# A change to a kernel

A Trainium2 kernel in raw Bass. Each change is traced through the code before it is run; then its result is given, and at the end why.

## The inputs

The reference program's inputs, by name, type and shape:

~~~text
L0_attn_x: float32 [16, 1024, 256]
L0_attn_ln_gamma: float32 [256]
L0_attn_ln_beta: float32 [256]
L0_attn_Wq: float32 [256, 256]
L0_attn_bq: float32 [256]
L0_attn_Wk: float32 [256, 256]
L0_attn_bk: float32 [256]
L0_attn_Wv: float32 [256, 256]
L0_attn_bv: float32 [256]
L0_attn_Wo: float32 [256, 256]
L0_attn_bo: float32 [256]
L0_ffn_combine_weights: float32 [2048, 8]
L0_ffn_top_idx: int32 [512, 8]
L0_ffn_W1: float32 [8, 256, 1024]
L0_ffn_b1: float32 [8, 1024]
L0_ffn_W2: float32 [8, 1024, 256]
L0_ffn_b2: float32 [8, 256]
L0_c: float32 [16, 256]
L0_wmod: float32 [256, 1536]
~~~

## The kernel

This version passes the check below. Parts that the changes do not touch are left out, as marked.

~~~python
from contextlib import ExitStack
import concourse.bass as bass
import numpy as np
from concourse import mybir
F32 = mybir.dt.float32
BF16 = mybir.dt.bfloat16
I32 = mybir.dt.int32
U32 = mybir.dt.uint32
ALU = mybir.AluOpType
ACT = mybir.ActivationFunctionType
AX = mybir.AxisListType
P = 128
HEADS = 16
NG = 4
HG = HEADS // NG
DMA = 16
EPS = 1e-5
# ... lines 18 to 22 left out
def wait_apart(eng, sem, value):
    eng.wait_ge(sem, value)
    eng.nop(nofuse=True)
def reuse(eng, sem, value):
    if not isinstance(value, int) or value > 0:
        eng.wait_ge(sem, value)
def split3(eng, link, src, hi, rest, mid, lo):
    link(eng.tensor_copy(hi, src))
    link(eng.tensor_tensor(rest, src, hi, ALU.subtract))
    link(eng.tensor_copy(mid, rest))
    return eng.tensor_tensor(lo, rest, mid, ALU.subtract)
def build(nc, a, out):
    x = a["L0_attn_x"]
    B, L, D = x.shape
    DH = D // HEADS
    T = L // P
# ... lines 39 to 57 left out
    with ExitStack() as outer:
# ... lines 59 to 66 left out
        ps = outer.enter_context(nc.psum_tensor("ps", [P, 8, 512], F32))
# ... lines 68 to 72 left out
def phase0(nc, a, ps, ident, mask, rope, w_all, wo, bias3, ones3, mods_d, bias_d, out_bias_d, b2_d, tok_d):
    B, _, D = mods_d.shape
    KC = D // P
    E = tok_d.shape[1] - D
    T = rope.shape[1]
    scale = (D // HEADS) ** -0.5
    with ExitStack() as ctx:
        sb = lambda n, s, d: ctx.enter_context(nc.sbuf_tensor(n, s, d))
        sem = lambda n: ctx.enter_context(nc.semaphore(n))
# ... lines 82 to 139 left out
        def _(sp):
            for dst, src in loads:
                sp.dma_start(dst, src).then_inc(loaded, DMA)
            with nc.allow_non_contiguous_dma("one column per contraction chunk"):
                for dst, src in small:
                    sp.dma_start(dst, src).then_inc(loaded, DMA)
# ... lines 146 to 158 left out
        def _(act):
            act.wait_ge(loaded, LOADED)
            nc.scalar.activation(e[:, :], c[:, :], ACT.Exp, scale=-1.0).then_inc(exp_done, 1)
        @block.tensor
        def _(pe):
            pe.wait_ge(loaded, LOADED)
            pe.wait_ge(silu_done, 1)
            for k in range(KC):
                last = pe.transpose(ps[:, 0, k * B:(k + 1) * B], silu[:, k * P:(k + 1) * P], ident[0:B, 0:B])
            last.then_inc(silu_t_done, 1)
            pe.wait_ge(silu_t_copied, 1)
            for n in range(3):
                for k in range(KC):
                    last = pe.matmul(ps[0:B, 1 + n, :], silu_t[:, k, :], wmod[:, k, n * 512:(n + 1) * 512],
                                     start=(k == 0), stop=(k == KC - 1))
            last.then_inc(mod_done, 1)
            for bank, lo, hi in ((4, 0, 2 * D), (5, 2 * D, 3 * D)):
                for k in range(KC):
                    last = pe.matmul(ps[0:1, bank, 0:hi - lo], beta[:, k:k + 1], w_raw[:, k, lo:hi],
                                     start=(k == 0), stop=(k == KC - 1))
            last.then_inc(bias_done, 1)
        @block.vector
        def _(dve):
            n = [0]
            def link(ins):
                n[0] += 1
                ins.then_inc(chain, 1)
                dve.wait_ge(chain, n[0])
            dve.memset(ones3[:, :], 1.0)
            dve.wait_ge(loaded, LOADED)
            dve.wait_ge(exp_done, 1)
            link(dve.tensor_scalar(e[:, :], e[:, :], 1.0, None, ALU.add))
            link(dve.reciprocal(e[:, :], e[:, :]))
            dve.tensor_tensor(silu[:, :], c[:, :], e[:, :], ALU.mult).then_inc(silu_done, 1)
            for k in range(KC):
                dve.tensor_scalar(w_all[:, k, 0:D], w_raw[:, k, 0:D], gamma[:, k:k + 1], scale, ALU.mult, ALU.mult)
                dve.tensor_scalar(w_all[:, k, D:3 * D], w_raw[:, k, D:3 * D], gamma[:, k:k + 1], None, ALU.mult)
            dve.wait_ge(silu_t_done, 1)
            dve.tensor_copy(silu_t[:, :, :], ps[:, 0, 0:KC * B].rearrange("p (k b) -> p k b", k=KC)) \
               .then_inc(silu_t_copied, 1)
            dve.wait_ge(mod_done, 1)
            link(dve.tensor_copy(mod[:, :, :].rearrange("b m d -> b (m d)"),
                                 ps[0:B, 1:4, :].rearrange("b n d -> b (n d)")))
            gates = mod[:, 2:6:3, :]
            link(dve.tensor_scalar(sign[:, :, :], gates, 0.0, 2.0, ALU.is_ge, ALU.mult))
            link(dve.scalar_tensor_tensor(size[:, :, :], gates, -1.0, gates, ALU.mult, ALU.max))
            link(dve.tensor_scalar(size[:, :, :], size[:, :, :], 0.25, None, ALU.max))
            link(dve.scalar_tensor_tensor(rows[:, M_GA:M_GB + 1:M_GB - M_GA, :], sign[:, :, :], -1.0, size[:, :, :],
                                          ALU.add, ALU.mult))
            link(dve.tensor_copy(rows[:, M_SA, :], mod[:, 0, :]))
            link(dve.tensor_copy(rows[:, M_SB, :], mod[:, 3, :]))
            link(dve.tensor_scalar(rows[:, M_CA1, :], mod[:, 1, :], 1.0, None, ALU.add))
            link(dve.tensor_scalar(rows[:, M_CB1, :], mod[:, 4, :], 1.0, None, ALU.add))
            link(dve.tensor_tensor(rows[:, M_A2, :], rows[:, M_GA, :], rows[:, M_CA1, :], ALU.mult))
            link(dve.tensor_tensor(ob[:, :], mod[:, 0, :], bo[:, :], ALU.add))
            link(dve.tensor_tensor(ob[:, :], ob[:, :], rows[:, M_GA, :], ALU.mult))
            split3(dve, link, ob[:, :], ob3[:, 0, :], ob_rest[:, :], ob3[:, 1, :], ob3[:, 2, :]).then_inc(rows_done, 1)
            dve.wait_ge(bias_done, 1)
            link(dve.tensor_tensor(beff[:, 0:2 * D], ps[0:1, 4, 0:2 * D], brow[:, 0:2 * D], ALU.add))
            link(dve.tensor_tensor(beff[:, 2 * D:3 * D], ps[0:1, 5, 0:D], brow[:, 2 * D:3 * D], ALU.add))
            link(dve.tensor_scalar(beff[:, 0:D], beff[:, 0:D], scale, None, ALU.mult))
            split3(dve, link, beff[:, :], beff3[:, 0, :], beff_rest[:, :], beff3[:, 1, :], beff3[:, 2, :]) \
                .then_inc(rows_done, 1)
            split3(dve, link, b2row[:, :], b2p[:, 0, :], b2_rest[:, :], b2p[:, 1, :], b2p[:, 2, :]) \
                .then_inc(rows_done, 1)
def phase1(nc, x, ps, ident, rope, w_all, bias3, ones3, mods_d, resid_d, q_d, k_d, v_d):
    B, L, D = x.shape
    T = L // P
    KC = D // P
    QK = 2 * D
    NV = HG * 2 * (D // HEADS)
    STORES = 2 * 3 * NG
    PS_X, PS_QK, PS_V, PS_T = 0, 2, 4, 6
    with ExitStack() as ctx:
        sb = lambda n, s, d: ctx.enter_context(nc.sbuf_tensor(n, s, d))
        sem = lambda n: ctx.enter_context(nc.semaphore(n))
        pair = lambda n: (sem(n + "0"), sem(n + "1"))
        xin = sb("xin", [P, 2, T, D], F32)
        mods = sb("mods_b", [P, 2, 3, D], F32)
        h1 = sb("h1", [P, 2, T, D], F32)
# ... lines 239 to 245 stand in the diff
        rsh = sb("rsh", [P, 2, T], F32)
        sd = sb("sd", [P, 2, T], F32)
        eps = sb("eps", [P, 1], F32)
        nmx = sb("nmx", [P, 2, T], F32)
        x_t = sb("x_t", [P, 2, KC, P], F32)
        m1 = sb("m1", [P, 2, QK], F32)
        m2 = sb("m2", [P, 2, QK], F32)
        qr = sb("qr", [P, 2, QK], F32)
        rest = sb("rest", [P, 2, QK], F32)
# ... lines 255 to 261 stand in the diff
        ones_set = sem("p1_ones_set")
        statx = sem("p1_statx")
        h1_done = sem("p1_h1")
        h_mul = sem("p1_h_mul")
        h_done = sem("p1_h")
        r_mul = sem("p1_r_mul")
        r_done = sem("p1_r")
        xn_done = sem("p1_xn")
        xt_done, xt_copied = sem("p1_xt"), sem("p1_xt_copied")
        qk_done, v_done, v_copied = sem("p1_qk"), sem("p1_v"), sem("p1_v_copied")
        rope_mul, rope_done = sem("p1_rope_mul"), sem("p1_rope")
        qt_done, hi_done, rest_done = sem("p1_qt"), sem("p1_hi"), sem("p1_rest")
        mid_done, lo_done = sem("p1_mid"), sem("p1_lo")
        stage_stored, v_stored, r_stored = pair("p1_stage_stored"), pair("p1_v_stored"), pair("p1_r_stored")
        block = ctx.enter_context(nc.Block())
        def batch(it, n):
            return it * 2 + n, it + n // 2, n % 2
# ... lines 279 to 284 stand in the diff
            both(batch(0, 2), batch(0, 1))
            with eng.Fori(1, B // 2 - 1) as it:
# ... lines 287 to 294 stand in the diff
            def front(bt):
                b, half, p = bt
                reuse(sp, r_done, b * T - T)
                reuse(sp, h_done, b * T - T)
                sp.dma_start(xin[:, p], x[b].rearrange("(t p) d -> p t d", p=P)).then_inc(x_in[p], DMA)
                sp.dma_start(mods[:, p], mods_d[b, 0:3, :].partition_broadcast(P)) \
                  .then_inc(mod_in[p], DMA)
            def back(bt):
                b, half, p = bt
                sp.wait_ge(r_done, b * T + T)
                sp.dma_start(resid_d[b], res[:, p]).then_inc(r_stored[p], DMA)
                sp.wait_ge(v_copied, b * T + T)
                for g in range(NG):
                    sp.dma_start(v_d[b, g], v_st[:, p, g].rearrange("p t n -> p (t n)")).then_inc(v_stored[p], DMA)
                sp.wait_ge(mid_done, b * T + T)
                sp.wait_ge(lo_done, b * T + T)
                for which, dst in enumerate((q_d, k_d)):
                    for g in range(NG):
                        for part in range(3):
                            sp.dma_start(dst[b, g, part],
                                         stage[64 * (g % 2):64 * (g % 2) + 64, p, part, 2 * which + g // 2, :]) \
                              .then_inc(stage_stored[p], DMA)
            front(batch(0, 0))
            front(batch(0, 1))
            def two(it):
                front(batch(it, 2))
                back(batch(it, 0))
                front(batch(it, 3))
                back(batch(it, 1))
            two(0)
            with sp.Fori(1, B // 2 - 1) as it:
                two(it)
            back(batch(B // 2 - 1, 0))
            back(batch(B // 2 - 1, 1))
            for p in range(2):
                sp.wait_ge(r_stored[p], DMA * (B // 2))
                sp.wait_ge(v_stored[p], DMA * NG * (B // 2))
# ... lines 332 to 358 stand in the diff
                dve.reciprocal(rsh[:, p, :], sd[:, 1, :]).then_inc(rsh_done, 1)
                dve.wait_ge(rsh_done, b + 1)
                reuse(dve, xt_done, b * T - T)
                for t in range(T):
                    dve.tensor_scalar(xn[:, p, t, :], h[:, p, t, :], agh[:, p, t, 0:1], rsh[:, p, t:t + 1],
                                      ALU.subtract, ALU.mult).then_inc(xn_done, 1)
            def rotate(bt, t):
                b, half, p = bt
                s = t % 2
                dve.wait_ge(qk_done, b * T + t + 1)
                reuse(dve, rope_done, b * T + t - 1)
                view = lambda y: y.rearrange("p (x i e) -> p x i e", i=8, e=2)
                cs = rope[:, t, :].rearrange("p (s i e) -> p s i e", s=2, e=2)
                tab = lambda s_: cs[:, s_:s_ + 1].to_broadcast([P, 32, 8, 2])
                bank = ps[:, PS_QK + s, :]
                dve.tensor_tensor(view(m1[:, s, :]), view(bank), tab(0), ALU.mult)
                dve.tensor_tensor(view(m2[:, s, :]), view(bank), tab(1), ALU.mult).then_inc(rope_mul, 1)
                dve.wait_ge(rope_mul, b * T + t + 1)
                reuse(dve, qt_done, b * T + t - 1)
                src = lambda y: y[:, s, :].rearrange("p (a h i e) -> p a h i e", a=8, h=HG, e=2)
                dst = qr[:, s, :].rearrange("p (a i e h) -> p a h i e", a=8, h=HG, e=2)
                for e in range(2):
                    ins = dve.tensor_tensor(dst[:, :, :, :, e], src(m1)[:, :, :, :, e], src(m2)[:, :, :, :, 1 - e],
                                            ALU.add)
                ins.then_inc(rope_done, 1)
            def take_rest(bt, t):
                b, half, p = bt
                s = t % 2
                dve.wait_ge(hi_done, b * T + t + 1)
                reuse(dve, lo_done, b * T + t - 1)
# ... lines 389 to 422 stand in the diff
                    nc.scalar.activation(h1[:, p, t, :], xin[:, p, t, :], ACT.Identity, bias=nmx[:, p, t:t + 1],
                                         scale=rsx[:, p, t:t + 1]).then_inc(h1_done, 1)
            def copy_x(bt, t):
                b, half, p = bt
                act.wait_ge(xt_done, b * T + t + 1)
                reuse(act, v_done, b * T + t - 1)
                nc.scalar.copy(x_t[:, t % 2], ps[:, PS_X + t % 2, 0:D].rearrange("p (k n) -> p k n", k=KC)) \
                  .then_inc(xt_copied, 1)
            def copy_v(bt, t):
                b, half, p = bt
                act.wait_ge(v_done, b * T + t + 1)
                if t == 0:
                    reuse(act, v_stored[p], half * (DMA * NG))
                dst = v_st[:, p, :, t, :].rearrange("p g (h n) -> p g h n", h=HG)[:, :, :, 0:D // HEADS]
                nc.scalar.copy(dst, ps[:, PS_V + t % 2, 0:D].rearrange("p (g h n) -> p g h n", g=NG, h=HG)) \
                  .then_inc(v_copied, 1)
            def high(bt, t):
                b, half, p = bt
                act.wait_ge(qt_done, b * T + t + 1)
                if t == 0:
                    reuse(act, stage_stored[p], half * (DMA * STORES))
                nc.scalar.copy(stage[:, p, 0, :, t * P:(t + 1) * P],
                               ps[:, PS_T + t % 2, :].rearrange("p (a n) -> p a n", a=4)).then_inc(hi_done, 1)
            def middle(bt, t):
                b, half, p = bt
# ... lines 448 to 464 stand in the diff
                        high(bk, t - 1)
                    elif not first:
                        high(before(bk), T - 1)
                    if t >= 2:
# ... lines 469 to 477 stand in the diff
                middle(bk, T - 2)
                middle(bk, T - 1)
            run(act, alone, both, tail)
        @block.gpsimd
        def _(pool):
            def scaled(bt, t):
                b, half, p = bt
                if t == 0:
                    pool.wait_ge(mod_in[p], half * DMA + DMA)
                    reuse(pool, xn_done, b * T - T)
                pool.wait_ge(h1_done, b * T + t + 1)
                pool.tensor_tensor(h[:, p, t, :], h1[:, p, t, :], mods[:, p, M_CA1, :], ALU.mult).then_inc(h_mul, 1)
                pool.wait_ge(h_mul, b * T + t + 1)
                pool.tensor_tensor(h[:, p, t, :], h[:, p, t, :], mods[:, p, M_SA, :], ALU.add).then_inc(h_done, 1)
            def residual(bt, t):
                b, half, p = bt
                if t == 0:
                    reuse(pool, r_stored[p], half * DMA)
                pool.tensor_tensor(res[:, p, t, :], h1[:, p, t, :], mods[:, p, M_A2, :], ALU.mult).then_inc(r_mul, 1)
                pool.wait_ge(r_mul, b * T + t + 1)
                pool.tensor_tensor(res[:, p, t, :], res[:, p, t, :], xin[:, p, t, :], ALU.add).then_inc(r_done, 1)
            def low(bt, t):
                b, half, p = bt
                pool.wait_ge(mid_done, b * T + t + 1)
                pool.tensor_tensor(stage[:, p, 2, :, t * P:(t + 1) * P],
                                   rest[:, t % 2, :].rearrange("p (a n) -> p a n", a=4),
                                   stage[:, p, 1, :, t * P:(t + 1) * P], ALU.subtract).then_inc(lo_done, 1)
            def front(fr):
                for t in range(T):
# ... lines 507 to 513 stand in the diff
                    elif not first:
                        low(before(bk), T + t - 2)
                    if fr is not None:
                        for u in (2 * (t % 4), 2 * (t % 4) + 1):
                            (scaled if t < 4 else residual)(fr, u)
            def tail(bk):
                low(bk, T - 2)
                low(bk, T - 1)
            pool.memset(eps[:, :], EPS)
            pool.memset(v_st[:, :, :, :, :], 1.0).then_inc(ones_set, 1)
            run(pool, front, both, tail)
        @block.tensor
        def _(pe):
            def turn_x(bt, t):
                b, half, p = bt
                pe.wait_ge(xn_done, b * T + t + 1)
                reuse(pe, xt_copied, b * T + t - 1)
                for k in range(KC):
                    ins = pe.transpose(ps[:, PS_X + t % 2, k * P:(k + 1) * P], xn[:, p, t, k * P:(k + 1) * P], ident[:, :])
                ins.then_inc(xt_done, 1)
            def project(bt, t):
                b, half, p = bt
                pe.wait_ge(xt_copied, b * T + t + 1)
                reuse(pe, rope_mul, b * T + t - 1)
                for bank, lo, hi, done in ((PS_QK + t % 2, 0, QK, qk_done), (PS_V + t % 2, QK, 3 * D, v_done)):
                    if bank >= PS_V:
                        reuse(pe, v_copied, b * T + t - 1)
                    o = ps[:, bank, 0:hi - lo]
                    pe.matmul(o, ones3[:, :], bias3[:, lo:hi], start=True, stop=False)
                    for k in range(KC):
                        ins = pe.matmul(o, x_t[:, t % 2, k, :], w_all[:, k, lo:hi], start=False, stop=(k == KC - 1))
                    ins.then_inc(done, 1)
            def turn_qk(bt, t):
                b, half, p = bt
                pe.wait_ge(rope_done, b * T + t + 1)
                reuse(pe, rest_done, b * T + t - 1)
# ... lines 550 to 568 stand in the diff
    DH = q_d.shape[3] // HG
    ROWS = len(Q_TERMS) * DH
    AUG = ROWS + 3
    HALF = L // 2
    PIECES = []
    for c in range(2):
        block = lambda j, at: (j, at, max(j * P, c * HALF), (c + 1) * HALF - max(j * P, c * HALF))
        PIECES += [(c, [block(j, 0)]) for j in range(4 * c + 1)]
        PIECES += [(c, [block(4 * c + 1, 0), block(4 * c + 3, 384)]), (c, [block(4 * c + 2, 0)])]
    diag = lambda piece: piece[1][0][0] >= 4 * piece[0]
    width = lambda piece: sum(w for _, _, _, w in piece[1])
    HALF0 = sum(c == 0 for c, _ in PIECES)
    NPC = len(PIECES)
    NEXP = NPC * HG
    cut = lambda pieces: sum(len(p[1]) for p in pieces if diag(p))
    NSEL = cut(PIECES)
    LAG = 2
    WIDE, NARROW = [], []
    for h in range(HG):
        for i in range(T):
            if i >= 4:
                WIDE.append((h, i, 0, 512))
            w = (i % 4 + 1) * P
            (WIDE if w == 512 else NARROW).append((h, i, 512 * (i // 4), w))
    NCH = len(WIDE) + len(NARROW)
    CHUNKS, WITH = [], []
    for i in range(NPC):
        take = (i + 1) * NCH // NPC - i * NCH // NPC
        for kinds in ("n" * (take - 3), "w", "n", "w"):
            WITH.append(range(len(CHUNKS), len(CHUNKS) + len(kinds)))
            CHUNKS += [(NARROW if kind == "n" and NARROW else WIDE).pop(0) for kind in kinds]
    TURN = 6
    USERS = NCH + 1
    NLD = 9
    PS_B, PS_A, PS_O = 0, 3, 6
    BANKS = 3
    UNITS = NG
    AHEAD = 2
    RING = 5
    with ExitStack() as ctx:
        sb = lambda n, s, d: ctx.enter_context(nc.sbuf_tensor(n, s, d))
        sem = lambda n: ctx.enter_context(nc.semaphore(n))
        many = lambda n, k: [sem(f"{n}{i}") for i in range(k)]
        q = sb("q_rows", [P, UNITS, HG, L], BF16)
        k = sb("k_rows", [P, UNITS, HG, L], BF16)
        v = sb("v_rows", [P, UNITS, T, HG, 2 * DH], F32)
        prob = sb("prob", [P, RING, HG, 512], F32)
        junk = sb("junk", [P, BANKS, 512], BF16)
        mx = sb("mx", [P, 2, HG, T], F32)
        mx0 = sb("mx0", [P, 2, HG, 4], F32)
        m_rest = sb("m_rest", [HG * T, P], F32)
        m3 = sb("m3", [HG * T, 2, 3, P], BF16)
        o_sb = sb("o_sb", [P, 2, HALF], F32)
        qk_in, v_in, m_in = many("p2_qk_in", UNITS), many("p2_v_in", UNITS), many("p2_m_in", UNITS)
        ones_set = sem("p2_ones_set")
        a_ready, a_free = sem("p2_a_ready"), sem("p2_a_free")
        turned, turn_free = sem("p2_turned"), sem("p2_turn_free")
        max_done = sem("p2_max_done")
        m_chain = sem("p2_m_chain")
        m_parts, m_saved = sem("p2_m_parts"), sem("p2_m_saved")
        b_ready, exp_done, sel_done = sem("p2_b_ready"), sem("p2_exp"), sem("p2_sel")
        pv_done, o_copied = sem("p2_pv"), sem("p2_o_copied")
        o_stored = many("p2_o_stored", 2)
        block = ctx.enter_context(nc.Block())
        LAST = B - 1
        def unit(b, n):
            return b + n // NG, n % NG, b * NG + n
        def bank(g, n):
            return (n + g) % BANKS
        def earlier(u, g, n, per):
            return u * per + (n + 1 - BANKS if g or n else 0)
        assert NEXP % BANKS == 1 and USERS % BANKS == 1
        def chunk_bank(g, c):
            return PS_A + bank(g, c + (c >= TURN))
        def steps(eng, prologue, step, epilogue=lambda: None):
            prologue()
            for n in range(NG):
                step(unit(0, n), unit(0, n + AHEAD))
            with eng.Fori(1, LAST) as b:
                for n in range(NG):
# ... lines 649 to 653 left out
        def _(sp):
            def load(un):
                b, g, u = un
                row = lambda d, part, n: d[b, g, part:part + n].rearrange("s (d h) t -> (s d) h t", h=HG)
                for dst, src in (
# ... lines 659 to 661 left out
                ):
                    sp.dma_start(dst, src).then_inc(qk_in[g], DMA)
# ... lines 664 to 676 left out
            def step(un, ahead):
                b, g, u = un
                if ahead is not None:
# ... lines 680 to 685 left out
        def _(pool):
# ... lines 687 to 696 left out
            def prologue():
                for g in range(NG):
                    pool.memset(k[ROWS:P, g], 1.0).then_inc(ones_set, 1)
            steps(pool, prologue, step)
        @block.vector
        def _(dve):
            def chunk(un, c):
# ... lines 704 to 707 left out
                src = ps[:, at, 0:w]
                if i >= 4 and k0 == 0:
                    ins = dve.tensor_reduce(mx0[:, g % 2, h, i - 4:i - 3], src, AX.X, ALU.max)
                else:
                    ins = dve.tensor_tensor_reduce(junk[:, at - PS_A, 0:w], src, mask[:, 512 - w:512], 1.0, MASKED,
# ... lines 713 to 719 left out
            def negate(un, stage):
                b, g, u = un
                src = ps[0:HG * T, PS_A + bank((g + 1) % NG, TURN), 0:P]
                hi, mid, lo = (m3[:, g % 2, s, :] for s in range(3))
                if stage == 0:
                    dve.wait_ge(turned, u + 1)
                    reuse(dve, m_saved, u * DMA - DMA)
                    dve.tensor_scalar(hi, src, -1.0, None, ALU.mult).then_inc(m_chain, 1)
                elif stage == 1:
                    dve.wait_ge(m_chain, u * 2 + 1)
                    dve.scalar_tensor_tensor(m_rest[:, :], src, -1.0, hi, ALU.mult, ALU.subtract) \
                       .then_inc(turn_free, 1)
                elif stage == 2:
# ... lines 733 to 740 left out
            def whole(un, first=False):
                for c in range(NCH):
                    if c == 2 and not first:
                        finish(before(un))
                    if TURN <= c < TURN + 4 and not first:
                        negate(before(un), c - TURN)
                    chunk(un, c)
            def prologue():
                for n in range(AHEAD):
                    whole(unit(0, n), first=(n == 0))
            def step(un, ahead):
                if ahead is not None:
                    whole(ahead)
                elif un[1] == NG - AHEAD:
# ... lines 755 to 759 left out
        def _(act):
            def copy_out(un, c):
                b, g, u = un
                act.wait_ge(pv_done, u * NPC + (HALF0 if c == 0 else NPC))
                reuse(act, o_stored[c], u * DMA)
# ... lines 765 to 767 left out
            def exp(un, i):
                b, g, u = un
                w = width(PIECES[i])
                for h in range(HG):
                    n = i * HG + h
                    act.wait_ge(b_ready, u * NEXP + n + 1)
                    if h == 0:
                        reuse(act, pv_done, u * NPC + i + 1 - RING)
                    src = ps[:, PS_B + bank(g, n), 0:w]
                    nc.scalar.activation(prob[:, (g * NPC + i) % RING, h, 0:w], src, ACT.Exp).then_inc(exp_done, 1)
            def step(un, ahead, first=False):
                b, g, u = un
                for i in range(NPC):
                    exp(un, i)
                    if i == LAG and not first:
# ... lines 783 to 785 left out
            for n in range(NG):
                step(unit(0, n), None, first=(n == 0))
# ... lines 788 to 794 left out
        def _(pe):
            def scores_for_max(un, c):
# ... lines 797 to 801 left out
                if user - BANKS == TURN:
                    reuse(pe, turn_free, u)
                ahead_of = user - BANKS + 1 - (user - BANKS >= TURN)
                reuse(pe, a_free, u * NCH + (ahead_of if g or c else 0))
                pe.matmul(ps[:, chunk_bank(g, c), 0:w], q[0:ROWS, g, h, i * P:(i + 1) * P],
                          k[0:ROWS, g, h, k0:k0 + w], start=True, stop=True).then_inc(a_ready, 1)
            def turn_max(un, last=False):
                b, g, u = un
                pe.wait_ge(max_done, u + 1)
                pe.wait_ge(a_free, u * NCH + NCH + (0 if last else TURN - BANKS + 1))
                pe.transpose(ps[0:HG * T, PS_A + bank((g + 1) % NG, TURN), 0:P],
                             mx[:, g % 2].rearrange("p h t -> p (h t)"), ident[:, :]).then_inc(turned, 1)
            def scores_for_exp(un, i, h):
# ... lines 815 to 818 left out
                reuse(pe, exp_done, earlier(u, g, n, NEXP))
# ... lines 820 to 823 left out
            def weigh(un, i, part):
                b, g, u = un
                c, blocks = PIECES[i]
                if part == 0:
                    if i == 0:
                        pe.wait_ge(v_in[g], b * DMA + DMA)
                        reuse(pe, o_copied, u * 2 - 1)
                    if i == HALF0:
                        reuse(pe, o_copied, u * 2)
# ... lines 833 to 850 left out
            def prologue():
# ... lines 852 to 856 left out
                pe.wait_ge(ones_set, NG)
# ... lines 858 to 860 left out
            def step(un, ahead, first=False):
                b, g, u = un
                for i in range(NPC):
                    for h in range(HG):
                        scores_for_exp(un, i, h)
                        for c in WITH[i * HG + h] if ahead is not None else ():
# ... lines 867 to 869 left out
                        if ahead is None and g == NG - AHEAD and (i, h) == (1, 0):
                            turn_max(unit(LAST, NG - 1), last=True)
                        if h % 2 and i >= LAG:
                            weigh(un, i - LAG, h // 2)
                        elif h % 2 and not first:
                            weigh(before(un), NPC + i - LAG, h // 2)
            prologue()
            for n in range(NG):
                step(unit(0, n), unit(0, n + AHEAD), first=(n == 0))
# ... lines 879 to 886 left out
def phase3(nc, B, L, D, ps, ident, wo, ones3, mods_d, out_bias_d, resid_d, att_d, out):
    T = L // P
    KC = D // P
    DH = D // HEADS
    PS_A, PS_T, PS_C = 0, 2, 4
    with ExitStack() as ctx:
        sb = lambda n, s, d: ctx.enter_context(nc.sbuf_tensor(n, s, d))
        sem = lambda n: ctx.enter_context(nc.semaphore(n))
# ... lines 895 to 941 left out
        def _(dve):
            def work(b, half, p):
                dve.wait_ge(small_in[p], half * (2 * DMA) + 2 * DMA)
                reuse(dve, stored[p], half * DMA)
# ... lines 946 to 948 left out
                dve.wait_ge(res_in[p], half * DMA + DMA)
                for t in range(T + 2):
                    if t < T:
# ... lines 952 to 957 left out
                        reuse(dve, nt_done, b * T + t - 1)
# ... lines 959 to 968 left out
        def _(act):
            def work(b, half, p):
                for t in range(T):
                    act.wait_ge(nt_done, b * T + t + 1)
                    reuse(act, c_done, b * T + t - 1)
# ... lines 974 to 977 left out
        def _(pe):
            def work(b, half, p):
                pe.wait_ge(att_in[p], half * DMA + DMA)
                for t in range(T + 2):
                    s = t % 2
                    if t < T:
                        reuse(pe, norm_done, b * T + t - 1)
# ... lines 985 to 988 left out
                    if 1 <= t <= T:
                        r = t - 1
                        pe.wait_ge(norm_done, b * T + r + 1)
                        reuse(pe, nt_copied, b * T + r - 1)
# ... lines 993 to 996 left out
                    if t >= 2:
# ... lines 998 to 1001 left out
                        reuse(pe, x2_done, b * T + r - 1)
# ... lines 1003 to 1008 left out
def phase4(nc, a, SB, ps, ident, ones3, mods_d, b2_d, tok_d, out):
# ... lines 1010 to 1014 left out
    KC, CT, FT, NT = D // P, C // P, FF // P, SEL // P
    PER_B = NT // SB
    PS_X, PS_H, PS_Y, PS_S = 0, 2, 4, 6
    with ExitStack() as ctx:
        sb = lambda n, s, d: ctx.enter_context(nc.sbuf_tensor(n, s, d))
        sem = lambda n: ctx.enter_context(nc.semaphore(n))
# ... lines 1021 to 1024 left out
        st = sb("st4", [P, NT, 6], F32)
        ag = sb("ag4", [P, NT, 2], F32)
        eps = sb("eps4", [P, 1], F32)
# ... lines 1028 to 1044 left out
        loaded, x_in = sem("p4_loaded"), sem("p4_x_in")
# ... lines 1046 to 1048 left out
        xn_done, h_mul, v_mul, h_done, h_stored = sem("p4_xn"), sem("p4_h_mul"), sem("p4_v_mul"), sem("p4_h"), sem("p4_h_stored")
# ... lines 1050 to 1060 left out
        def _(sp):
            sp.dma_start(x2[:, :, :], out[0:SB].rearrange("b (t p) d -> p (b t) d", p=P)).then_inc(x_in, DMA)
# ... lines 1063 to 1077 left out
            sp.wait_ge(h_done, NT)
# ... lines 1079 to 1088 left out
        def _(pool):
            pool.wait_ge(loaded, DMA * NLOAD)
            for i, n in enumerate(range(BY_DVE, NT)):
# ... lines 1092 to 1095 left out
                pool.tensor_tensor(h2[:, n, :], h2[:, n, :], mods[:, b, 0, :], ALU.add).then_inc(h_done, 1)
# ... lines 1097 to 1105 left out
        def _(dve):
            dve.memset(eps[:, :], EPS)
            dve.wait_ge(x_in, DMA)
            for n in range(NT):
                ins = dve.bn_stats(st[:, n, :], x2[:, n, :])
            ins.then_inc(chain, 1)
            dve.wait_ge(chain, 1)
            for n in range(NT):
                ins = dve.bn_aggr(ag[:, n, :], st[:, n, :])
# ... lines 1115 to 1118 left out
            for n in [*range(BY_DVE, NT), *range(BY_DVE)]:
                dve.tensor_scalar(h2[:, n, :], x2[:, n, :], ag[:, n, 0:1], rs[:, n:n + 1], ALU.subtract, ALU.mult) \
# ... lines 1121 to 1125 left out
            for n in range(BY_DVE):
                dve.wait_ge(v_mul, n + 1)
                dve.tensor_tensor(h2[:, n, :], h2[:, n, :], mods[:, n // PER_B, 0, :], ALU.add).then_inc(h_done, 1)
# ... lines 1129 to 1164 left out
        def _(act):
            act.wait_ge(ag_done, 1)
            nc.scalar.activation(sd[:, :], ag[:, :, 1], ACT.Sqrt, bias=eps[:, :]).then_inc(sd_done, 1)
# ... lines 1168 to 1239 left out
def kernel(**inputs):
# ... lines 1241 to 1248 left out
    B, L, D = arrays['L0_attn_x'].shape
# ... lines 1250 to 1256 left out
~~~

## The check

Each version is built for the chip and then run in the instruction-level simulator with its race detector on. The run must end, and the outputs must be finite and agree with the reference within bounds. A version can fail by a data race, a semaphore race, a deadlock, NaN or inf, wrong values, a read of memory that it has not written, or a refusal by the build. The simulator fills memory that was never written with NaN and refuses most reads of bytes that still belong to an earlier tile.

## Change 1, to the kernel above

~~~diff
--- before.py
+++ after.py
@@ -239,7 +239,8 @@
         h = sb("h", [P, 2, T, D], F32)
         xn = sb("xn", [P, 2, T, D], F32)
         res = sb("res", [P, 2, T, D], F32)
-        st = sb("st", [P, T, 6], F32)
+        stx = sb("stx", [P, T, 6], F32)
+        sth = sb("sth", [P, T, 6], F32)
         agx = sb("agx", [P, 2, T, 2], F32)
         agh = sb("agh", [P, 2, T, 2], F32)
         rsx = sb("rsx", [P, 2, T], F32)
@@ -255,7 +256,7 @@
         stage = sb("stage", [P, 2, 3, 4, L], BF16)
         v_st = sb("v_st", [P, 2, NG, T, NV], F32)
         x_in, mod_in = pair("p1_x_in"), pair("p1_mod_in")
-        st_done = sem("p1_st")
+        stx_done, sth_done = sem("p1_stx"), sem("p1_sth")
         agx_done, agh_done = sem("p1_agx"), sem("p1_agh")
         sdx_done, sdh_done = sem("p1_sdx"), sem("p1_sdh")
         rsx_done, rsh_done = sem("p1_rsx"), sem("p1_rsh")
@@ -279,6 +280,9 @@
         def before(bt):
             b, half, p = bt
             return b - 1, half - (1 - p), 1 - p
+        def after(bt):
+            b, half, p = bt
+            return b + 1, half + p, 1 - p
         def run(eng, front, both, tail):
             front(batch(0, 0))
             both(batch(0, 1), batch(0, 0), first=True)
@@ -287,8 +291,8 @@
                 both(batch(it, 1), batch(it, 0))
                 both(batch(it, 2), batch(it, 1))
             last = B // 2 - 1
-            both(batch(last, 1), batch(last, 0))
-            both(None, batch(last, 1))
+            both(batch(last, 1), batch(last, 0), more=False)
+            both(None, batch(last, 1), more=False)
             tail(batch(last, 1))
         @block.sync
         def _(sp):
@@ -332,27 +336,38 @@
                 sp.wait_ge(stage_stored[p], DMA * STORES * (B // 2))
         @block.vector
         def _(dve):
-            def stats(src, ag, n):
+            def take_x(bt, tiles):
+                b, half, p = bt
+                if 0 in tiles:
+                    dve.wait_ge(x_in[p], half * DMA + DMA)
+                for t in tiles:
+                    ins = dve.bn_stats(stx[:, t, :], xin[:, p, t, :])
+                ins.then_inc(stx_done, 1)
+            def join_x(bt, takes):
+                b, half, p = bt
+                wait_apart(dve, stx_done, takes)
                 for t in range(T):
-                    ins = dve.bn_stats(st[:, t, :], src[:, t, :])
-                ins.then_inc(st_done, 1)
-                wait_apart(dve, st_done, n + 1)
-                for t in range(T):
-                    ins = dve.bn_aggr(ag[:, t, :], st[:, t, :])
-                return ins
-            def front_x(bt):
-                b, half, p = bt
-                dve.wait_ge(x_in[p], half * DMA + DMA)
-                stats(xin[:, p], agx[:, p], b * 2).then_inc(agx_done, 1)
+                    ins = dve.bn_aggr(agx[:, p, t, :], stx[:, t, :])
+                ins.then_inc(agx_done, 1)
+            def invert_x(bt):
+                b, half, p = bt
                 dve.wait_ge(sdx_done, b + 1)
                 dve.reciprocal(rsx[:, p, :], sd[:, 0, :]).then_inc(rsx_done, 1)
                 dve.wait_ge(rsx_done, b + 1)
                 dve.scalar_tensor_tensor(nmx[:, p, :], agx[:, p, :, 0], -1.0, rsx[:, p, :], ALU.mult, ALU.mult) \
                    .then_inc(statx, 1)
-            def front_h(bt):
-                b, half, p = bt
-                dve.wait_ge(h_done, b * T + T)
-                stats(h[:, p], agh[:, p], b * 2 + 1).then_inc(agh_done, 1)
+            def take_h(bt, tiles):
+                b, half, p = bt
+                dve.wait_ge(h_done, b * T + tiles[-1] + 1)
+                for t in tiles:
+                    ins = dve.bn_stats(sth[:, t, :], h[:, p, t, :])
+                ins.then_inc(sth_done, 1)
+            def join_h(bt):
+                b, half, p = bt
+                wait_apart(dve, sth_done, b * 4 + 4)
+                for t in range(T):
+                    ins = dve.bn_aggr(agh[:, p, t, :], sth[:, t, :])
+                ins.then_inc(agh_done, 1)
             def front_xn(bt):
                 b, half, p = bt
                 dve.wait_ge(sdh_done, b + 1)
@@ -389,34 +404,48 @@
                 dve.tensor_tensor(rest[:, s, :].rearrange("p (a n) -> p a n", a=4),
                                   ps[:, PS_T + s, :].rearrange("p (a n) -> p a n", a=4),
                                   stage[:, p, 0, :, t * P:(t + 1) * P], ALU.subtract).then_inc(rest_done, 1)
-            def both(fr, bk, first=False):
+            def both(fr, bk, first=False, more=True):
                 if fr is not None:
-                    front_x(fr)
+                    invert_x(fr)
                 for t in range(T):
                     rotate(bk, t)
+                    if fr is not None and 1 <= t <= 4:
+                        take_h(fr, [2 * t - 2, 2 * t - 1])
+                    if fr is not None and t == 5:
+                        join_h(fr)
+                    if more and t in (5, 6):
+                        take_x(after(fr), range(4 * (t - 5), 4 * (t - 5) + 4))
+                    if more and t == 7:
+                        join_x(after(fr), fr[0] * 2 + 4)
                     if t >= 1:
                         take_rest(bk, t - 1)
                     elif not first:
                         take_rest(before(bk), T - 1)
-                    if t == 5 and fr is not None:
-                        front_h(fr)
-                    if t == 6 and fr is not None:
+                    if fr is not None and t == 6:
                         front_xn(fr)
             def front(fr):
-                front_x(fr)
-                front_h(fr)
+                for n in range(2):
+                    bt = batch(0, n)
+                    for k in range(2):
+                        take_x(bt, range(4 * k, 4 * k + 4))
+                    join_x(bt, 2 * n + 2)
+                    if n == 0:
+                        invert_x(fr)
+                for k in range(4):
+                    take_h(fr, [2 * k, 2 * k + 1])
+                join_h(fr)
                 front_xn(fr)
             run(dve, front, both, lambda bk: take_rest(bk, T - 1))
         @block.scalar
         def _(act):
             def root(bt, which, ag, ready, done):
                 b, half, p = bt
+                reuse(act, rsh_done if which else rsx_done, b)
                 act.wait_ge(ready, b + 1)
                 nc.scalar.activation(sd[:, which, :], ag[:, p, :, 1], ACT.Sqrt, bias=eps[:, :]).then_inc(done, 1)
             def front(bt, tiles):
                 b, half, p = bt
                 if 0 in tiles:
-                    root(bt, 0, agx, agx_done, sdx_done)
                     act.wait_ge(statx, b + 1)
                     reuse(act, r_mul, b * T - T)
                 for t in tiles:
@@ -448,17 +477,13 @@
                 act.wait_ge(rest_done, b * T + t + 1)
                 nc.scalar.copy(stage[:, p, 1, :, t * P:(t + 1) * P],
                                rest[:, t % 2, :].rearrange("p (a n) -> p a n", a=4)).then_inc(mid_done, 1)
-            def both(fr, bk, first=False):
+            def both(fr, bk, first=False, more=True):
                 if first:
                     copy_x(bk, 0)
                 for t in range(T):
                     if t + 1 < T:
                         copy_x(bk, t + 1)
-                    elif fr is not None:
-                        copy_x(fr, 0)
                     copy_v(bk, t)
-                    if fr is not None and t == 6:
-                        root(fr, 1, agh, agh_done, sdh_done)
                     if fr is not None and t < 4:
                         front(fr, range(2 * t, 2 * t + 2))
                     if t >= 1:
@@ -469,9 +494,16 @@
                         middle(bk, t - 2)
                     elif not first:
                         middle(before(bk), T + t - 2)
-            act.wait_ge(ones_set, 1)
+                    if fr is not None and t == 5:
+                        root(fr, 1, agh, agh_done, sdh_done)
+                if fr is not None:
+                    copy_x(fr, 0)
+                if more:
+                    root(after(fr), 0, agx, agx_done, sdx_done)
             def alone(fr):
+                root(fr, 0, agx, agx_done, sdx_done)
                 front(fr, range(T))
+                root(after(fr), 0, agx, agx_done, sdx_done)
                 root(fr, 1, agh, agh_done, sdh_done)
             def tail(bk):
                 high(bk, T - 1)
@@ -507,7 +539,7 @@
                     scaled(fr, t)
                 for t in range(T):
                     residual(fr, t)
-            def both(fr, bk, first=False):
+            def both(fr, bk, first=False, more=True):
                 for t in range(T):
                     if t >= 2:
                         low(bk, t - 2)
@@ -550,19 +582,19 @@
                 for j in range(4):
                     ins = pe.transpose(ps[:, PS_T + t % 2, j * P:(j + 1) * P], qr[:, t % 2, j * P:(j + 1) * P], ident[:, :])
                 ins.then_inc(qt_done, 1)
-            def both(fr, bk, first=False):
+            def both(fr, bk, first=False, more=True):
                 if first:
                     turn_x(bk, 0)
                 for t in range(T):
                     if t + 1 < T:
                         turn_x(bk, t + 1)
-                    elif fr is not None:
-                        turn_x(fr, 0)
                     project(bk, t)
                     if t >= 1:
                         turn_qk(bk, t - 1)
                     elif not first:
                         turn_qk(before(bk), T - 1)
+                if fr is not None:
+                    turn_x(fr, 0)
             run(pe, lambda fr: None, both, lambda bk: turn_qk(bk, T - 1))
 def phase2(nc, B, L, ps, ident, mask, q_d, k_d, v_d, max_d, att_d):
     T = L // P
~~~

### Trace

1. The hunks, in order.
 - `st` is split into `stx` and `sth`, each `[P, T, 6]` F32 in SBUF.
 - `st_done` is split into `stx_done` and `sth_done`.
 - `after(bt)` is added, giving the next batch. `run` passes `more=False` to its last two `both` calls.
 - Vector: `stats`/`front_x`/`front_h` become `take_x`, `join_x`, `invert_x`, `take_h`, `join_h`. They touch `stx`, `sth`, `agx`, `agh`, `rsx`, `nmx`.
 - Vector `both` and `front`: the pieces are placed at chosen t, and batch b+1's x statistics are taken early.
 - Scalar `root` gains a wait on `rsx_done`/`rsh_done`. `front` loses its root.
 - Scalar `both`: `copy_x(fr, 0)` moves to the end, `root(.., 1)` moves to t == 5, and `root(after(fr), 0)` is added. `act.wait_ge(ones_set, 1)` is deleted. `alone` gains two roots.
 - gpsimd: signature only.
 - PE: `turn_x(fr, 0)` moves to the end of `both`.

2. Space grows by T*6*4 bytes per partition for one buffer (192 bytes at T = 8, the value the t-indices imply). No sum is needed. The operands are of the same kinds and memories as before.

3. `after` on batch (b, half, p): p = 0 gives (b+1, half, 1) and p = 1 gives (b+1, half+1, 0). This inverts `before`. Batch 1 is (1, 0, 1), so its successor is (2, 1, 0), and `take_x` waits `x_in[0]` at 1*16+16 = 32, the second load of that slot. This closes.

4. Counts of `stx_done`. `front` runs two takes for batch 0 and joins at 2, then two for batch 1 and joins at 4. In `both(1, 0)` the takes for batch 2 at t = 5 and 6 give 5 and 6, and `join_x(after(fr), fr[0] * 2 + 4)` waits 6. For fr = 2 it waits 8, after batch 3's takes. With fr = B-1, `more=False` skips both. `sth_done` gets four per batch and `join_h` waits `b * 4 + 4`. These agree.

5. Can `stx` be overwritten while `bn_aggr` reads it? After `join_x` the next `take_x` lies behind `invert_x`, which waits `sdx_done`. That comes from a root behind `agx_done`, so the aggregate has finished. In `front`, `invert_x(fr)` stands between the two batches. For `sth`, `front_xn` waits `sdh_done` behind `agh_done`. Closed.

6. `sd[:, 0, :]` has one slot. Root of batch 1 waits `rsx_done` at 1, incremented by the reciprocal that read batch 0's root. Column 1 waits `rsh_done` likewise. The added `reuse` lines hold.

7. Does the start hang? Scalar `alone(0)`: root 0 waits `agx_done` 1, given by the first join. Vector then waits `sdx_done` 1 and raises `statx` 1. Scalar makes h1 and gpsimd scales it. Vector meanwhile takes batch 1 (loaded by the unconditional `front(batch(0, 1))`) and raises `agx_done` 2. Scalar's `root(after(fr), 0)` needs `rsx_done` 1 and `agx_done` 2, both reached. `root(fr, 1)` needs `agh_done` 1, after `h_done` 8. No cycle.

8. A middle trip, `both(1, 0)`. At t = 4 Vector takes h tiles 6 and 7, so it needs gpsimd's `scaled` at its t = 3. That follows `low(0, 1)`, which waits `mid_done` 2. `middle(0, 1)` on Scalar is at t = 3 and needs `take_rest(0, 1)`, issued on Vector at t = 2. Scalar's `front` tiles 6 and 7 at t = 3 precede its `high`. No cycle.
 At t = 5 `join_h` raises `agh_done` 2, and Scalar's root at t = 5 follows `high(0, 4)` and `middle(0, 3)`, which need Vector only up to t = 4 and PE's `turn_qk(4)` after `rotate(5)`. Vector at t = 6 waits `sdh_done` 2. `take_rest(4)` at t = 5 needs that `high(0, 4)`, issued before the root. No cycle.
 At the end PE's `turn_x(fr, 0)` waits `xn_done`, produced at t = 6, and `copy_x(fr, 0)` follows it. Root for batch 2 waits `agx_done` 3 from t = 7.

9. Does the early `take_x` outrun the loader? Batch 2 is loaded after `r_done` and `h_done` reach 8, all from batch 0, in `front`. Batch 3 is loaded after `back(batch 0)`, which needs `lo_done` 8 and `mid_done` 8. Those come at t = 1 of `both(2, 1)`, before `take_x` of batch 3 at t = 5 of that call. Batch 4 waits for `back(batch 1)` in the same way, inside `both(3, 2)`. Closed. In the last two calls nothing is taken ahead.

10. Now the deleted wait. gpsimd still runs
 `pool.memset(eps[:, :], EPS)`
 `pool.memset(v_st[:, :, :, :, :], 1.0).then_inc(ones_set, 1)`.
 `ones_set` marks these as finished, and the removed `act.wait_ge(ones_set, 1)` was Scalar's wait on it. Scalar's block is now printed whole across listing and diff, and no wait on phase 1's `ones_set` remains in it; Vector's phase 1 body has none either.

11. Does another chain order `eps` before its first reader? That reader is `nc.scalar.activation(sd[:, which, :], ..., ACT.Sqrt, bias=eps[:, :])` in `root(batch 0, 0)`. Its waits are `reuse(act, rsx_done, 0)`, which emits nothing at value 0, and `agx_done` 1. `agx_done` comes from Vector's `join_x`, behind `stx_done` and `x_in[0]`. `x_in[0]` comes from sp's load, whose `reuse` values are 0*T - T, negative, so it waits for nothing. gpsimd's first waits are in `scaled`, later and in the other direction. So no path leads from the memset to this read. The Trainium skill's overview says engines run in parallel with their own instruction streams and synchronise only through semaphores, so the write of `eps` and the read are unordered.

12. Could it be NaN instead? gpsimd's tiny memset is its first instruction in this phase, while the reader sits behind a load whose fixed cost is about 2 µs by the Trainium skill's DMA page. The value will very likely be there in time, so the fault is the missing order, not the data.

13. `v_st` had the same guard. `copy_v` writes parts of it on Scalar, and the big memset is tied to it only through gpsimd program order ahead of `h_done`. The Trainium skill's GPSIMD page warns that consecutive Pool instructions are no barrier between the Q7 cores, so this is a second, weaker suspect, met later.

14. Ranking: the `eps` race comes first, at Scalar's first Sqrt, and holds on every schedule. The `v_st` ordering is second. Counts, slots and cross-engine cycles otherwise close. The forecast is a data race reported on `eps` between the gpsimd memset and the ScalarE read.

Verdict before the run: it fails with a data race (chance of passing: 4 in 100).

### Result

The version failed with a data race.

~~~text
RaceCondition: Single-core race (core 0)
READ(eps) without proper synchronization with prior op WRITE(eps) which is Pool instruction #5, but this READ is only synchronized with Pool instructions through #4.
Prior Instruction I-2169 :  PL Memset out=[dt.float32@eps_set:[[1, 128], [1, 1]]] mode=Const constant=925353388 
Current Instruction I-1561 : ACT Activation wait:S[p1_agx]>=1 out=[dt.float32@sd_set:[[16, 128], [1, 8]]] in=[dt.float32@agx_set+1:[[32, 128], [2, 8]], dt.float32@eps_set:[[1, 128], [1, 1]], 1, 0] func=ActivationFunctionType.Sqrt  update:S[p1_sdx]++1
~~~

## Trying a fix

Steps 10 and 11 found it: Pool #5 is the `eps` memset, and the Sqrt waiting only `p1_agx` >= 1 is synchronised through #4. Restoring `act.wait_ge(ones_set, 1)` ahead of Scalar's roots orders both memsets, so it also covers step 13's `v_st`.

~~~diff
--- before.py
+++ after.py
@@ -501,4 +501,5 @@
                 if more:
                     root(after(fr), 0, agx, agx_done, sdx_done)
+            act.wait_ge(ones_set, 1)
             def alone(fr):
                 root(fr, 0, agx, agx_done, sdx_done)
~~~

The wait runs once, before `run` issues the first root. `ones_set` reaches 1 with the second Pool memset, which follows the `eps` memset in the same queue, as in the passing kernel. Neither memset waits on Scalar, so no cycle is added, and no buffer or count changes. The remaining risk is a fault in the early `take_x` or the moved roots that the first race hid; the traced counts and slots close, so it weighs little. Chance of passing: 94 in 100.

The patched version passed the check.

The pass confirms that the deleted wait was the missing order; the patched version was not run on a chip. The patch cures the race, but adds more order than `eps` needs: the first root also waits for the `v_st` memset. It gives up that overlap and the wait's removal. `v_st` needed no mending, since the `h_done` chain reaches `copy_v`.

## Why change 1 failed

The rule is the one in the Trainium skill's overview: engines run in parallel and synchronise only through semaphores. Before the change, `ones_set` protected `eps` although its memset carries no increment: it precedes the signalling `v_st` memset in gpsimd's order, on the same partitions. A chip has the same missing order and could take a stale bias, although the memset probably lands well before the load does.

The trace in hindsight. Steps 10 and 11 decided it: the deleted wait, then no other path to the `Sqrt`.

Two details in step 8 are false. The first is "PE's `turn_qk(4)` after `rotate(5)`". `turn_qk(0, 4)` waits `rope_done` at 0*8+4+1 = 5, given by `rotate(0, 4)`. The second is the label "A middle trip": `both(1, 0)` is the first call of `both` in `run`, made with `first=True`, so its `before(bk)` branches are skipped. The conclusion of no cycle stands.

Step 13's doubt is closed by the code. The `v_st` memset and `scaled` both start at partition 0 over all 128, so each core does its share in order. The chain `h_done`, `xn_done`, `xt_done`, `xt_copied`, `v_done` then reaches `copy_v`. The patched version restores the `ones_set` wait, so its pass does not test this chain alone.

The pass also supports the slot and cycle findings of steps 4 to 9 in the simulator. Step 12's timing remains an estimate.

To carry over. When a restructuring deletes a wait on an engine, list every buffer written or read before the matching increment, including earlier unsignalled writes such as `eps`, and find for the first later read or write of each written buffer on another engine (`copy_v` writes `v_st`), and for the first later write of each read one, another semaphore path from the writing or reading engine.
